# A change to a kernel

A Trainium2 kernel in raw Bass. Each change is traced through the code before it is run; then its result is given, and at the end why.

## The inputs

The reference program's inputs, by name, type and shape:

~~~text
dense_ctx: float32 [1024, 16]
ids: int32 [1024, 32]
tbl_0: float32 [12500, 32]
tbl_1: float32 [1000, 32]
tbl_2: float32 [1250, 32]
tbl_3: float32 [125000, 32]
tbl_4: float32 [1250, 32]
tbl_5: float32 [125000, 32]
tbl_6: float32 [1000, 32]
tbl_7: float32 [12500, 32]
tbl_8: float32 [125000, 32]
tbl_9: float32 [1250, 32]
tbl_10: float32 [12500, 32]
tbl_11: float32 [1250, 32]
tbl_12: float32 [1000, 32]
tbl_13: float32 [1250, 32]
tbl_14: float32 [1000, 32]
tbl_15: float32 [125000, 32]
tbl_16: float32 [1250, 32]
tbl_17: float32 [1250, 32]
tbl_18: float32 [1250, 32]
tbl_19: float32 [12500, 32]
tbl_20: float32 [1000, 32]
tbl_21: float32 [1000, 32]
tbl_22: float32 [1250, 32]
tbl_23: float32 [1000, 32]
tbl_24: float32 [1250, 32]
tbl_25: float32 [1000, 32]
tbl_26: float32 [125000, 32]
tbl_27: float32 [1250, 32]
tbl_28: float32 [125000, 32]
tbl_29: float32 [12500, 32]
tbl_30: float32 [1250, 32]
tbl_31: float32 [12500, 32]
W_top1: float32 [272, 512]
b_top1: float32 [512]
W_top2: float32 [512, 256]
b_top2: float32 [256]
W_top3: float32 [256, 1]
L0_rec_filter_0: float32 [1, 1024, 128]
L0_rec_filter_1: float32 [1, 4096, 128]
~~~

## The kernel

This version passes the check below. Lines that stand in the diff are not repeated here, as marked.

~~~python
import concourse.bass as bass
from concourse import mybir
from contextlib import ExitStack
F32 = mybir.dt.float32
F32R = mybir.dt.float32r
U32 = mybir.dt.uint32
ALU = mybir.AluOpType
ACT = mybir.ActivationFunctionType
AX = mybir.AxisListType
P = 128
BATCH, FIELDS, DIM = 1024, 32, 32
TILES = BATCH // P
N1, N2 = 128, 128
DENSE = 16
HID1, HID2 = 512, 256
STEPS = 4
GROUPS = TILES * DIM // STEPS
GROUPS_PER_TILE = DIM // STEPS
# ... lines 19 to 35 stand in the diff
def flat(g):
    return g[0] * 2 + g[1]
def is_first(g):
    return isinstance(g[0], int) and flat(g) == 0
def tile_of(group, most=TILES - 1):
    tile = group >> 3
# ... lines 42 to 47 stand in the diff
        def sb(name, shape, dt=F32):
            return ctx.enter_context(nc.sbuf_tensor(name, shape, dt))
        def pb(name):
            return ctx.enter_context(nc.psum_tensor(name, [P, 512], F32))
        def sem(name):
            return ctx.enter_context(nc.semaphore(name))
        ids_sb = sb("ids_sb", [P, TILES, FIELDS], mybir.dt.int32)
        index = sb("index", [P, 2, FIELDS], mybir.dt.int32)
        emb = sb("emb", [P, 2, FIELDS, DIM])
        emb_d = emb[:, :, :, :].rearrange("p t f d -> p t d f")
# ... lines 58 to 63 stand in the diff
        w0_sum = sb("w0_sum", [P, CHUNKS, N1])
        w0_hi = sb("w0_hi", [P, CHUNKS, N1], F32R)
        w0_lo = sb("w0_lo", [P, CHUNKS, N1], F32R)
        w1_hi = sb("w1_hi", [P, FIELDS * N2], F32R)
# ... lines 68 to 80 stand in the diff
        wt3 = sb("wt3", [P, HID2 // P])
        bt1 = sb("bt1", [P, HID1 // P])
# ... lines 83 to 92 stand in the diff
        gv_ps = [pb(f"gv_ps{i}") for i in range(RING_V)]
        tail_ps = [zt_ps, c_ps, *gs_ps, *gv_ps]
        ids_in = sem("ids_in")
        w0_in = sem("w0_in")
        w1_in = sem("w1_in")
        mlp_in = sem("mlp_in")
        out_done = sem("out_done")
        ident_ready = sem("ident_ready")
        index_ready = sem("index_ready")
        gathered = sem("gathered")
        w0_zeroed = sem("w0_zeroed")
        w0_summed = sem("w0_summed")
        w0_hi_ready = sem("w0_hi_ready")
        w0_ready = sem("w0_ready")
        w1_hi_ready = sem("w1_hi_ready")
        w1_ready = sem("w1_ready")
        xe_ready = sem("xe_ready")
        xs_ready = sem("xs_ready")
        z_ready = sem("z_ready")
        zt_ready = sem("zt_ready")
        z_hi_ready = sem("z_hi_ready")
        z_lo_ready = sem("z_lo_ready")
        chunk_done = sem("chunk_done")
        p_hi_ready = sem("p_hi_ready")
        p_lo_ready = sem("p_lo_ready")
        sum1_done = sem("sum1_done")
        gs_ready = sem("gs_ready")
# ... lines 120 to 130 stand in the diff
        h1_ready = sem("h1_ready")
        m2_done = sem("m2_done")
        h2_ready = sem("h2_ready")
        m3_done = sem("m3_done")
        y_ready = sem("y_ready")
        PAIRS_LOOPED = GROUPS // 2 - 1
        block = ctx.enter_context(nc.Block())
# ... lines 138 to 152 stand in the diff
            sp.dma_start(wt1[:, 0:2, :], w_top1[0:2 * P, :].rearrange("(a p) n -> p a n", p=P)).then_inc(mlp_in, 16)
            sp.dma_start(wt1[0:DENSE, 2, :], w_top1[2 * P:2 * P + DENSE, :]).then_inc(mlp_in, 16)
            sp.dma_start(wt2[:, :, :], w_top2.rearrange("(a p) n -> p a n", p=P)).then_inc(mlp_in, 16)
            sp.dma_start(wt3[:, :], w_top3).then_inc(mlp_in, 16)
            sp.dma_start(bt1[:, :], b_top1).then_inc(mlp_in, 16)
            sp.dma_start(bt2[:, :], b_top2).then_inc(mlp_in, 16)
            sp.wait_ge(y_ready, 2)
            sp.dma_start(out.rearrange("b n -> n b"), y_sb[:, :]).then_inc(out_done, 16)
            sp.wait_ge(out_done, 16)
        MLP_IN = 7 * 16
        @block.gpsimd
        def _(pool):
            def take_index(tile, buf, after):
                if after is not None:
                    pool.wait_ge(gathered, after)
                pool.tensor_copy(index[:, buf, :], ids_sb[:, bass.ds(tile, 1), :].rearrange("p a f -> p (a f)"))\
                    .then_inc(index_ready, 1)
            def gather(field, buf):
                pool.indirect_dma_start(
# ... lines 172 to 193 stand in the diff
                    for gt in range(GROUPS_PER_TILE):
                        if more and gt == 0:
                            tile = pair * 2 + odd
# ... lines 197 to 209 stand in the diff
            for field in range(FIELDS):
                gather(field, 0)
            pool.memset(ident[:, :], 0.0).then_inc(ident_ready, 1)
# ... lines 213 to 229 stand in the diff
                act.wait_ge(gathered, tile_of(flat(g)) * (FIELDS * 16) + FIELDS * 16)
            def copy_xe(g):
                tile, d = tile_of(flat(g)), (flat(g) & (GROUPS_PER_TILE - 1)) * STEPS
                src = emb_d[:, bass.ds(tile & 1, 1), bass.ds(d, STEPS), :].rearrange("p a d f -> p (a d) f")
                act.activation(xe[:, :, 0:FIELDS], src, ACT.Copy).then_inc(xe_ready, 1)
                act.activation(xe[:, :, FIELDS:XE], src[:, :, 0:XE - FIELDS], ACT.Copy).then_inc(xe_ready, 1)
            def copy_xs(g, buf):
                tile, d = tile_of(flat(g)), (flat(g) & (GROUPS_PER_TILE - 1)) * STEPS
# ... lines 238 to 259 stand in the diff
                nxt, par = later(g, 1), g[1]
                act.wait_ge(xs_ready, count(1, g, 0))
                for s in range(SLOTS):
                    if prepare and s == XE_SLOT:
                        act.wait_ge(z_ready, count(1, nxt, 0))
# ... lines 265 to 278 stand in the diff
                        copy_xs(nxt, 1 - par)
            act.wait_ge(w0_summed, 1)
            act.activation(w0_hi[:, :, :], w0_sum[:, :, :], ACT.Copy).then_inc(w0_hi_ready, 1)
            act.wait_ge(w1_in, 16)
            act.activation(w1_hi[:, :], w1_sb, ACT.Copy).then_inc(w1_hi_ready, 1)
            zero = (0, 0)
            wait_xe(zero)
            copy_xe(zero)
            copy_xs(zero, 0)
            act.wait_ge(z_ready, 1)
            copy_xe((0, 1))
            for k in range(CHUNKS):
                high(zero, k, k % 2)
            relu_high(zero, 0)
            act.wait_ge(w1_ready, 1)
            with act.Fori(0, PAIRS_LOOPED) as pair:
                for par in range(2):
                    period((pair, par), True, True)
            period((PAIRS_LOOPED, 0), True, False)
            period((PAIRS_LOOPED, 1), False, False)
            act.wait_ge(t_ready, 4)
            for a in range(2):
                act.activation(h0[:, 1, a * 512:(a + 1) * 512], tail_ps[a][:, :], ACT.Copy).then_inc(h0_ready, 1)
                act.activation(h0[0:DENSE, 2, a * 512:(a + 1) * 512], tail_ps[2 + a][0:DENSE, :], ACT.Copy)\
                    .then_inc(h0_ready, 1)
            for o in range(HID1 // P):
                for a in range(2):
                    act.wait_ge(m1_done, o * 2 + a + 1)
                    act.activation(h1[:, o, a * 512:(a + 1) * 512], tail_ps[4 + (o * 2 + a) % 4][:, :], ACT.Relu,
                                   bias=bt1[:, o:o + 1]).then_inc(h1_ready, 1)
            for o in range(HID2 // P):
                for a in range(2):
                    act.wait_ge(m2_done, o * 2 + a + 1)
                    act.activation(h2[:, o, a * 512:(a + 1) * 512], tail_ps[o * 2 + a][:, :], ACT.Relu,
                                   bias=bt2[:, o:o + 1]).then_inc(h2_ready, 1)
            for a in range(2):
                act.wait_ge(m3_done, a + 1)
# ... lines 316 to 332 stand in the diff
                                         in1=p_hi[:, buf, :].bitcast(F32), op0=ALU.max, op1=ALU.subtract)\
                    .then_inc(p_lo_ready, 1)
                if not (is_first(g)):
                    dve.wait_ge(sum1_done, count(1, g, -1))
# ... lines 337 to 375 stand in the diff
                            if s == LO_SLOT[k]:
# ... lines 377 to 430 stand in the diff
        @block.tensor
        def _(pe):
            def transpose_chunk(g, k):
                if k == 0:
# ... lines 435 to 459 stand in the diff
                pe.matmul(to, hi, w_lo, start=False, stop=False)
                pe.matmul(to, lo, w_hi, start=False, stop=True).then_inc(ready, 1)
            def period(g, layer1):
                nxt, par = later(g, 1), g[1]
                pe.wait_ge(p_lo_ready, count(1, g, 0))
                for s in range(SLOTS):
                    if layer1:
                        for k in range(CHUNKS):
                            if s == M_SLOT[k]:
                                multiply_chunk(nxt, k, ((1 - par) * CHUNKS + k) % 2)
                            if s == T_SLOT[k]:
                                transpose_chunk(nxt, k)
                    g_bank(g, s)
            pe.wait_ge(ident_ready, 2)
            for k in range(CHUNKS):
                transpose_chunk((0, 0), k)
                if k == 0:
                    pe.wait_ge(w0_ready, 1)
                multiply_chunk((0, 0), k, k % 2)
            pe.wait_ge(w1_ready, 1)
            with pe.Fori(0, PAIRS_LOOPED) as pair:
                for par in range(2):
# ... lines 482 to 493 stand in the diff
                                        ident[:, :])
                last.then_inc(t_ready, 1)
            pe.wait_ge(h0_ready, 5)
            for o in range(HID1 // P):
                for a in range(2):
                    i = o * 2 + a
                    if i >= 4:
                        pe.wait_ge(h1_ready, i - 3)
                    cols = slice(a * 512, (a + 1) * 512)
                    to = tail_ps[4 + i % 4][:, :]
                    pe.matmul(to, wt1[:, 0, o * P:(o + 1) * P], h0[:, 0, cols], start=True, stop=False)
                    pe.matmul(to, wt1[:, 1, o * P:(o + 1) * P], h0[:, 1, cols], start=False, stop=False)
                    pe.matmul(to, wt1[0:DENSE, 2, o * P:(o + 1) * P], h0[0:DENSE, 2, cols], start=False, stop=True)\
                        .then_inc(m1_done, 1)
            pe.wait_ge(h1_ready, 8)
            for o in range(HID2 // P):
                for a in range(2):
                    for k in range(HID1 // P):
                        last = pe.matmul(tail_ps[o * 2 + a][:, :], wt2[:, k, o * P:(o + 1) * P],
                                         h1[:, k, a * 512:(a + 1) * 512], start=(k == 0), stop=(k == HID1 // P - 1))
                    last.then_inc(m2_done, 1)
            pe.wait_ge(h2_ready, 4)
            for a in range(2):
                for k in range(HID2 // P):
                    last = pe.matmul(tail_ps[4 + a][0:1, :], wt3[:, k:k + 1], h2[:, k, a * 512:(a + 1) * 512],
                                     start=(k == 0), stop=(k == HID2 // P - 1))
                last.then_inc(m3_done, 1)
def kernel(**inputs):
    import numpy as np
    import concourse.bacc as bacc
    from concourse.bass_utils import run_bass_kernel_spmd
    nc = bacc.Bacc("TRN2", target_bir_lowering=False, num_devices=1)
    arrays = {}
    def dram(name, a):
        a = np.ascontiguousarray(a)
        arrays[name] = a
        return nc.dram_tensor(name, a.shape, mybir.dt.from_np(a.dtype), kind="ExternalInput").ap()
    w0 = np.asarray(inputs["L0_rec_filter_0"])[0]
    pairs = [(h, (h + k) % FIELDS) for k in range(OFFSETS) for h in range(FIELDS)][:PAIRS]
    ids = dram("ids", inputs["ids"])
    dense = dram("dense_ctx", inputs["dense_ctx"])
    tables = [dram(f"tbl_{f}", inputs[f"tbl_{f}"]) for f in range(FIELDS)]
    w_top1, w_top2 = dram("W_top1", inputs["W_top1"]), dram("W_top2", inputs["W_top2"])
    b_top1, b_top2, w_top3 = (
        dram(n, np.asarray(inputs[n]).reshape(-1, P).T) for n in ("b_top1", "b_top2", "W_top3"))
    w0_a = dram("w0_a", w0[np.array([h * FIELDS + m for h, m in pairs])])
    w0_b = dram("w0_b", w0[np.array([m * FIELDS + h for h, m in pairs])])
    w1 = dram("w1", np.asarray(inputs["L0_rec_filter_1"])[0])
    out = nc.dram_tensor("y", (BATCH, 1), F32, kind="ExternalOutput").ap()
    dlrm_tower(nc, ids, dense, tables, w_top1, b_top1, w_top2, b_top2, w_top3, w0_a, w0_b, w1, out)
    r = run_bass_kernel_spmd(nc, [arrays], core_ids=[0])
    return r.results[0]["y"]
~~~

## The check

Each version is built for the chip and then run in the instruction-level simulator with its race detector on. The run must end, and the outputs must be finite and agree with the reference within bounds. A version can fail by a data race, a semaphore race, a deadlock, NaN or inf, wrong values, a read of memory that it has not written, or a refusal by the build. The simulator fills memory that was never written with NaN and refuses most reads of bytes that still belong to an earlier tile. The race detector takes semaphore waits and drains, with what follows from them, as order. Queue order serves between TensorE's matmuls and transposes, except in the row-tile case below; on another engine it does not order a compute instruction's write after an earlier compute instruction's read, whatever the distance. It also counts as data races, when nothing orders them, two engines on one PSUM bank and 32-partition quadrant, reads included; two matmuls from different row tiles of one tiling mode into one bank and quadrant; and two Pool instructions in which different Q7 cores both read or both write the same 16 partitions, the cores being counted from each operand's start partition. A wait on an engine's compute instruction covers its earlier compute instructions. Most reads of SBUF or PSUM bytes last written under another tensor's name are refused, padding included.

## Change 1, to the kernel above

~~~diff
--- before.py
+++ after.py
@@ -19,17 +19,22 @@
 COLS = STEPS * P
 OFFSETS = FIELDS // 2 + 1
 PAIRS = FIELDS * (FIELDS // 2) + FIELDS // 2
-CHUNKS = -(-PAIRS // P)
-ZCOLS = CHUNKS * P
+FULL = FIELDS * (FIELDS // 2) // P
+CHUNKS = FULL + 1
+ORDER = [0, 1, 2, 4, 3]
+ZCOLS = FULL * P
 XE = FIELDS + FIELDS // 2
 BANKS = FIELDS * N2 // 512
 HPB = 512 // N2
 SLOTS = STEPS * BANKS
-HALF = SLOTS // 2
-HSTEP = BANKS // 2
+PATTERN = ["SVSSVSVS", "VSVSVSVS"] * (STEPS // 2)
+OWNER = "".join(PATTERN)
+S_BANKS, V_BANKS = OWNER.count("S"), OWNER.count("V")
+S_MOST = max(p.count("S") for p in PATTERN)
 RING_S, RING_V = 2, 4
 V_AHEAD = RING_V * HPB
-GATHERS_BY = [6, 6, 6, 6, 6, 2, 0, 0]
+TREE = [p.count("S") - 2 for p in PATTERN]
+GATHERS_BY = [5, 5, 5, 6, 6, 5, 0, 0]
 def count(per_group, g, event):
     pair, odd = g
     return pair * (2 * per_group) + (odd * per_group + event + 1)
@@ -42,6 +47,8 @@
     return tile if isinstance(tile, int) else tile.with_bounds(min_val=0, max_val=most)
 def later(g, n):
     return (g[0], g[1] + n)
+def own(s):
+    return OWNER[:s].count(OWNER[s]), OWNER[s - s % BANKS:s].count(OWNER[s])
 def dlrm_tower(nc, ids, dense, tables, w_top1, b_top1, w_top2, b_top2, w_top3, w0_a, w0_b, w1, out):
     ctx = ExitStack()
     with ctx:
@@ -58,6 +65,7 @@
         xe = sb("xe", [P, STEPS, XE])
         xs = sb("xs", [P, 2, STEPS, FIELDS])
         z = sb("z", [P, STEPS, ZCOLS])
+        z_far = sb("z_far", [P, STEPS * FIELDS])
         z_hi = sb("z_hi", [P, 2, COLS], F32R)
         z_lo = sb("z_lo", [P, 2, COLS], F32R)
         w0_sb = sb("w0_sb", [P, 2, CHUNKS, N1])
@@ -68,13 +76,13 @@
         w1_lo = sb("w1_lo", [P, FIELDS * N2], F32R)
         p_hi = sb("p_hi", [P, 2, COLS], F32R)
         p_lo = sb("p_lo", [P, 2, COLS], F32R)
-        scaled = sb("scaled", [P, 2, HSTEP * 512])
-        part_s = sb("part_s", [P, 2, N2])
-        part_v = sb("part_v", [P, 2, N2])
-        both_v = sb("both_v", [P, N2])
-        cur2 = sb("cur2", [P, N2])
+        scaled = sb("scaled", [P, 2, S_MOST * 512])
+        part_s = sb("part_s", [P, 2, STEPS, 2, N2])
+        part_v = sb("part_v", [P, 2, STEPS, 2, N2])
+        parts = sb("parts", [P, STEPS, 2, N2])
+        cur2 = sb("cur2", [P, STEPS, N2])
         sum1 = sb("sum1", [P, TILES, COLS])
-        sum2 = sb("sum2", [P, TILES + 1, N2])
+        sum2 = sb("sum2", [P, TILES + 1, STEPS * N2])
         ident = sb("ident", [P, P])
         wt1 = sb("wt1", [P, 3, HID1])
         wt2 = sb("wt2", [P, HID1 // P, HID2])
@@ -83,10 +91,12 @@
         bt2 = sb("bt2", [P, HID2 // P])
         dense_sb = sb("dense_sb", [P, TILES, DENSE])
         h0 = sb("h0", [P, 3, BATCH])
-        h1 = sb("h1", [P, HID1 // P, BATCH])
-        h2 = sb("h2", [P, HID2 // P, BATCH])
         y_sb = sb("y_sb", [1, BATCH])
-        w1_sb = scaled[:, :, :].rearrange("p a n -> p (a n)")
+        z2 = sb("z2", [P, TILES, N2])
+        flat_scaled = scaled[:, :, :].rearrange("p a n -> p (a n)")
+        w1_sb = flat_scaled[:, 0:FIELDS * N2]
+        h1 = flat_scaled[:, 0:HID1 // P * BATCH].rearrange("p (o b) -> p o b", b=BATCH)
+        h2 = z[:, :, :].rearrange("p c k -> p (c k)").rearrange("p (o b) -> p o b", b=BATCH)
         zt_ps = pb("zt_ps")
         c_ps = pb("c_ps")
         gs_ps = [pb(f"gs_ps{i}") for i in range(RING_S)]
@@ -120,11 +130,12 @@
         gv_ready = sem("gv_ready")
         gs_free = sem("gs_free")
         added = sem("added")
-        both_ready = sem("both_ready")
-        part_s_ready = sem("part_s_ready")
         tree = sem("tree")
+        folded = sem("folded")
+        parts_ready = sem("parts_ready")
         cur2_ready = sem("cur2_ready")
         sum2_done = sem("sum2_done")
+        z2_ready = sem("z2_ready")
         t_ready = sem("t_ready")
         h0_ready = sem("h0_ready")
         m1_done = sem("m1_done")
@@ -138,15 +149,16 @@
         @block.sync
         def _(sp):
             sp.dma_start(ids_sb[:, :, :], ids.rearrange("(t p) f -> p t f", p=P)).then_inc(ids_in, 16)
-            full = (CHUNKS - 1) * P
             sp.wait_ge(w0_zeroed, 1)
-            sp.dma_start(w0_sb[:, 0, 0:CHUNKS - 1, :],
-                         w0_a[0:full, :].rearrange("(c p) n -> p c n", p=P)).then_inc(w0_in, 16)
-            sp.dma_start(w0_sb[0:PAIRS - full, 0, CHUNKS - 1, :], w0_a[full:PAIRS, :]).then_inc(w0_in, 16)
+            sp.dma_start(w0_sb[:, 0, 0:FULL, :],
+                         w0_a[0:ZCOLS, :].rearrange("(c p) n -> p c n", p=P)).then_inc(w0_in, 16)
             sp.dma_start(w0_sb[FIELDS:P, 1, 0, :], w0_b[FIELDS:P, :]).then_inc(w0_in, 16)
-            sp.dma_start(w0_sb[:, 1, 1:CHUNKS - 1, :],
-                         w0_b[P:full, :].rearrange("(c p) n -> p c n", p=P)).then_inc(w0_in, 16)
-            sp.dma_start(w0_sb[0:PAIRS - full, 1, CHUNKS - 1, :], w0_b[full:PAIRS, :]).then_inc(w0_in, 16)
+            sp.dma_start(w0_sb[:, 1, 1:FULL, :],
+                         w0_b[P:ZCOLS, :].rearrange("(c p) n -> p c n", p=P)).then_inc(w0_in, 16)
+            for c in range(STEPS):
+                rows = slice(c * FIELDS, c * FIELDS + PAIRS - ZCOLS)
+                sp.dma_start(w0_sb[rows, 0, FULL, :], w0_a[ZCOLS:PAIRS, :]).then_inc(w0_in, 16)
+                sp.dma_start(w0_sb[rows, 1, FULL, :], w0_b[ZCOLS:PAIRS, :]).then_inc(w0_in, 16)
             sp.dma_start(w1_sb.rearrange("p (h n) -> p h n", n=N2),
                          w1.rearrange("(h m) n -> m h n", m=N1)).then_inc(w1_in, 16)
             sp.dma_start(dense_sb[:, :, :], dense.rearrange("(t p) k -> p t k", p=P)).then_inc(mlp_in, 16)
@@ -172,22 +184,25 @@
                     out=emb[:, buf, field, :], out_offset=None, in_=tables[field],
                     in_offset=bass.IndirectOffsetOnAxis(ap=index[:, buf, field:field + 1].bitcast(U32), axis=0),
                 ).then_inc(gathered, 16)
-            def add_up(pair, step):
-                n = pair * (2 * GROUPS_PER_TILE * STEPS) + step
-                buf = step % 2
-                pool.wait_ge(gs_free, n * HSTEP + HSTEP + RING_S)
-                pool.tensor_tensor(scaled[:, buf, 0:1024], scaled[:, buf, 0:1024], scaled[:, buf, 1024:2048],
-                                   ALU.add).then_inc(tree, 1)
-                pool.wait_ge(tree, n * 3 + 1)
-                pool.tensor_tensor(scaled[:, buf, 0:512], scaled[:, buf, 0:512], scaled[:, buf, 512:1024],
-                                   ALU.add).then_inc(tree, 1)
-                pool.wait_ge(tree, n * 3 + 2)
-                pool.tensor_tensor(scaled[:, buf, 0:256], scaled[:, buf, 0:256], scaled[:, buf, 256:512],
-                                   ALU.add).then_inc(tree, 1)
-                pool.wait_ge(tree, n * 3 + 3)
-                pool.wait_ge(cur2_ready, n + 1)
-                pool.tensor_tensor(part_s[:, buf, :], scaled[:, buf, 0:128], scaled[:, buf, 128:256],
-                                   ALU.add).then_inc(part_s_ready, 1)
+            def add_up(pair, group, c):
+                g = pair * (2 * GROUPS_PER_TILE) + group
+                buf, banks = scaled[:, c % 2, :], PATTERN[c].count("S")
+                here = g * S_BANKS + RING_S + sum(p.count("S") for p in PATTERN[:c])
+                done = g * sum(TREE) + sum(TREE[:c])
+                pool.wait_ge(gs_free, here + 4)
+                pool.tensor_tensor(buf[:, 0:1024], buf[:, 0:1024], buf[:, 1024:2048], ALU.add).then_inc(tree, 1)
+                pool.wait_ge(tree, done + 1)
+                pool.tensor_tensor(buf[:, 0:512], buf[:, 0:512], buf[:, 512:1024], ALU.add).then_inc(tree, 1)
+                for b in range(4, banks):
+                    pool.wait_ge(gs_free, here + b + 1)
+                    pool.wait_ge(tree, done + b - 2)
+                    pool.tensor_tensor(buf[:, 0:512], buf[:, 0:512], buf[:, b * 512:(b + 1) * 512],
+                                       ALU.add).then_inc(tree, 1)
+                if c == 0:
+                    pool.wait_ge(parts_ready, g + 1)
+                pool.wait_ge(tree, done + banks - 2)
+                to = part_s[:, group % 2, c, :, :].rearrange("p a n -> p (a n)")
+                pool.tensor_tensor(to, buf[:, 0:256], buf[:, 256:512], ALU.add).then_inc(folded, 1)
             def two_tiles(pair, last):
                 for odd in range(2):
                     more = not (last and odd)
@@ -197,13 +212,13 @@
                             pool.wait_ge(xs_ready, tile * GROUPS_PER_TILE + 1)
                             take_index(tile + 1, 1 - odd, tile * (FIELDS * 16) + FIELDS * 16)
                             pool.wait_ge(index_ready, tile + 2)
-                        add_up(pair, (odd * GROUPS_PER_TILE + gt) * STEPS)
+                        add_up(pair, odd * GROUPS_PER_TILE + gt, 0)
                         if more:
                             at = sum(GATHERS_BY[:gt])
                             for field in range(at, at + GATHERS_BY[gt]):
                                 gather(field, 1 - odd)
                         for c in range(1, STEPS):
-                            add_up(pair, (odd * GROUPS_PER_TILE + gt) * STEPS + c)
+                            add_up(pair, odd * GROUPS_PER_TILE + gt, c)
             pool.wait_ge(ids_in, 16)
             take_index(0, 0, None)
             pool.wait_ge(index_ready, 1)
@@ -213,17 +228,18 @@
             pool.wait_ge(ident_ready, 1)
             pool.affine_select(out=ident[:, :], in_=ident[:, :], compare_op=ALU.not_equal, fill=1.0,
                                base=0, pattern=[[-1, P]], channel_multiplier=1).then_inc(ident_ready, 1)
-            pool.memset(part_s[:, :, :], 0.0).then_inc(part_s_ready, 2)
+            pool.memset(part_s[:, :, :, :, :], 0.0).then_inc(folded, 2)
             with pool.Fori(0, TILES // 2 - 1) as pair:
                 two_tiles(pair, False)
             two_tiles(TILES // 2 - 1, True)
-        T_SLOT = [1 + 5 * k for k in range(CHUNKS)]
+        T_SLOT = [0, 5, 10, 15, 19]
         HI_SLOT = T_SLOT
-        LO_SLOT = [2 + 5 * k for k in range(CHUNKS)]
-        M_SLOT = [5 + 5 * k for k in range(CHUNKS)]
-        P_HI_SLOT, P_LO_SLOT = 26, 27
-        XE_SLOT, XS_SLOT = 8, 16
-        Z_SLOT = [23, 25, 29, 31]
+        LO_SLOT = [t + 1 for t in T_SLOT]
+        M_SLOT = [5, 10, 15, 19, 23]
+        P_HI_SLOT, P_LO_SLOT = 24, 25
+        XE_SLOT, XS_SLOT = 18, 9
+        Z_SLOT = [28, 31]
+        JOIN_SLOT = [12, 13, 14]
         @block.scalar
         def _(act):
             def wait_xe(g):
@@ -238,22 +254,25 @@
                 src = emb_d[:, bass.ds(tile & 1, 1), bass.ds(d, STEPS), :].rearrange("p a d f -> p (a d) f")
                 act.activation(xs[:, buf, :, :], src, ACT.Copy).then_inc(xs_ready, 1)
             def high(g, k, buf):
+                cols = P if ORDER[k] == FULL else COLS
                 act.wait_ge(zt_ready, count(CHUNKS, g, k))
                 if not (is_first(g) and k < 2):
                     act.wait_ge(chunk_done, count(CHUNKS, g, k - 2))
-                act.activation(z_hi[:, buf, :], zt_ps[:, :], ACT.Copy).then_inc(z_hi_ready, 1)
+                act.activation(z_hi[:, buf, 0:cols], zt_ps[:, 0:cols], ACT.Copy).then_inc(z_hi_ready, 1)
             def relu_high(g, buf):
                 act.wait_ge(chunk_done, count(CHUNKS, g, CHUNKS - 1))
                 act.activation(p_hi[:, buf, :], c_ps[:, :], ACT.Relu).then_inc(p_hi_ready, 1)
-            def scale_bank(g, c, q):
-                i = c * HSTEP + q
-                act.wait_ge(gs_ready, count(HALF, g, i))
-                if q == 0:
-                    act.wait_ge(part_s_ready, count(STEPS, g, c))
+            def scale_bank(g, s):
+                c, q = s // BANKS, s % BANKS
+                i, at = own(s)
+                if at == 0:
+                    act.wait_ge(folded, count(STEPS, g, c))
+                act.wait_ge(gs_ready, count(S_BANKS, g, i))
+                bank = gs_ps[(g[1] % 2 * S_BANKS + i) % RING_S]
                 for j in range(HPB):
-                    h = 2 * q * HPB + j
-                    last = act.activation(scaled[:, c % 2, (q * HPB + j) * N2:(q * HPB + j + 1) * N2],
-                                          gs_ps[i % RING_S][:, j * N2:(j + 1) * N2], ACT.Copy,
+                    h = q * HPB + j
+                    last = act.activation(scaled[:, c % 2, (at * HPB + j) * N2:(at * HPB + j + 1) * N2],
+                                          bank[:, j * N2:(j + 1) * N2], ACT.Copy,
                                           scale=xs[:, g[1] % 2, c, h:h + 1])
                 last.then_inc(gs_free, 1)
             def period(g, layer1, prepare):
@@ -265,14 +284,14 @@
                         wait_xe(later(g, 2))
                     if layer1:
                         if s == XS_SLOT:
-                            act.wait_ge(added, V_AHEAD + count(HALF * HPB, g, -1))
+                            act.wait_ge(added, V_AHEAD + count(V_BANKS * HPB, g, -1))
                         for k in range(CHUNKS):
                             if s == HI_SLOT[k]:
                                 high(nxt, k, ((1 - par) * CHUNKS + k) % 2)
                         if s == P_HI_SLOT:
                             relu_high(nxt, 1 - par)
-                    if s % 2 == 0:
-                        scale_bank(g, s // BANKS, s % BANKS // 2)
+                    if OWNER[s] == "S":
+                        scale_bank(g, s)
                     if prepare and s == XE_SLOT:
                         copy_xe(later(g, 2))
                     if layer1 and s == XS_SLOT:
@@ -316,17 +335,21 @@
                 act.activation(y_sb[:, a * 512:(a + 1) * 512], tail_ps[4 + a][0:1, :], ACT.Copy).then_inc(y_ready, 1)
         @block.vector
         def _(dve):
-            def products(c):
-                row = xe[:, c, 0:FIELDS]
+            def products(half):
+                row = xe[:, 2 * half, 0:FIELDS]
                 part = row.ap[0]
-                here = bass.AP(row.tensor, row.offset, [part, [0, OFFSETS], [1, FIELDS]])
-                beyond = bass.AP(row.tensor, row.offset, [part, [1, OFFSETS], [1, FIELDS]])
-                to = z[:, c, 0:OFFSETS * FIELDS].rearrange("p (k h) -> p k h", h=FIELDS)
+                here = bass.AP(row.tensor, row.offset, [part, [XE, 2], [0, OFFSETS - 1], [1, FIELDS]])
+                beyond = bass.AP(row.tensor, row.offset, [part, [XE, 2], [1, OFFSETS - 1], [1, FIELDS]])
+                to = z[:, 2 * half:2 * half + 2, :].rearrange("p c (k h) -> p c k h", h=FIELDS)
                 return dve.tensor_tensor(to, here, beyond, ALU.mult)
+            def far_products():
+                return dve.tensor_tensor(z_far[:, :].rearrange("p (c h) -> p c h", h=FIELDS),
+                                         xe[:, :, 0:FIELDS], xe[:, :, FIELDS // 2:XE], ALU.mult)
             def low(g, k, buf):
+                cols = P if ORDER[k] == FULL else COLS
                 dve.wait_ge(z_hi_ready, count(CHUNKS, g, k))
-                dve.tensor_tensor(z_lo[:, buf, :], zt_ps[:, :], z_hi[:, buf, :].bitcast(F32), ALU.subtract)\
-                    .then_inc(z_lo_ready, 1)
+                dve.tensor_tensor(z_lo[:, buf, 0:cols], zt_ps[:, 0:cols], z_hi[:, buf, 0:cols].bitcast(F32),
+                                  ALU.subtract).then_inc(z_lo_ready, 1)
             def relu_low(g, buf):
                 dve.wait_ge(p_hi_ready, count(1, g, 0))
                 dve.scalar_tensor_tensor(out=p_lo[:, buf, :], in0=c_ps[:, :], scalar=0.0,
@@ -337,39 +360,48 @@
                 total = sum1[:, bass.ds(tile_of(flat(g)), 1), :].rearrange("p a n -> p (a n)")
                 dve.scalar_tensor_tensor(out=total, in0=c_ps[:, :], scalar=0.0, in1=total,
                                          op0=ALU.max, op1=ALU.add).then_inc(sum1_done, 1)
-            def scale_and_add(g, c, q):
-                i = c * HSTEP + q
-                dve.wait_ge(gv_ready, count(HALF, g, i))
+            def scale_and_add(g, s):
+                c, q = s // BANKS, s % BANKS
+                i, at = own(s)
+                dve.wait_ge(gv_ready, count(V_BANKS, g, i))
+                bank = gv_ps[(g[1] % 2 * V_BANKS + i) % RING_V]
                 for j in range(HPB):
-                    n, h = q * HPB + j, (2 * q + 1) * HPB + j
-                    src, run = gv_ps[i % RING_V][:, j * N2:(j + 1) * N2], part_v[:, n % 2, :]
+                    h = q * HPB + j
+                    src, run = bank[:, j * N2:(j + 1) * N2], part_v[:, g[1] % 2, c, j % 2, :]
                     by = xs[:, g[1] % 2, c, h:h + 1]
-                    if n < 2:
-                        if n == 0:
-                            dve.wait_ge(both_ready, count(STEPS, g, c))
+                    if at == 0 and j < 2:
                         op = dve.tensor_scalar(run, src, by, None, ALU.mult)
                     else:
-                        dve.wait_ge(added, V_AHEAD + count(HALF * HPB, g, c * HSTEP * HPB + n - 2))
+                        dve.wait_ge(added, V_AHEAD + count(V_BANKS * HPB, g, i * HPB + j - 2))
                         op = dve.scalar_tensor_tensor(out=run, in0=src, scalar=by, in1=run,
                                                       op0=ALU.mult, op1=ALU.add)
                     op.then_inc(added, 1)
-            def join(g, c):
-                dve.wait_ge(added, V_AHEAD + count(HALF * HPB, g, (c + 1) * HSTEP * HPB - 1))
-                dve.wait_ge(cur2_ready, count(STEPS, g, c) + 1)
-                dve.tensor_tensor(both_v[:, :], part_v[:, 0, :], part_v[:, 1, :], ALU.add).then_inc(both_ready, 1)
-            def finish(g, c):
-                dve.wait_ge(both_ready, count(STEPS, g, c))
-                dve.wait_ge(part_s_ready, count(STEPS, g, c) + 1)
-                dve.wait_ge(sum2_done, count(STEPS, g, c))
-                dve.tensor_tensor(cur2[:, :], both_v[:, :], part_s[:, (c + 1) % 2, :], ALU.add).then_inc(cur2_ready, 1)
-                dve.wait_ge(cur2_ready, count(STEPS, g, c) + 1)
-                tile = tile_of(flat(g) + (GROUPS_PER_TILE if c else GROUPS_PER_TILE - 1), TILES)
-                total = sum2[:, bass.ds(tile, 1), :].rearrange("p a n -> p (a n)")
-                dve.scalar_tensor_tensor(out=total, in0=cur2[:, :], scalar=0.0, in1=total,
-                                         op0=ALU.max, op1=ALU.add).then_inc(sum2_done, 1)
+            def join(g, stage):
+                buf = (g[1] + 1) % 2
+                if stage == 0:
+                    dve.wait_ge(folded, count(STEPS, g, 0) + 1)
+                    dve.wait_ge(added, V_AHEAD + count(V_BANKS * HPB, g, -1))
+                    dve.tensor_tensor(parts[:, :, :, :], part_v[:, buf, :, :, :], part_s[:, buf, :, :, :],
+                                      ALU.add).then_inc(parts_ready, 1)
+                if stage == 1:
+                    dve.wait_ge(parts_ready, count(1, g, 0) + 1)
+                    dve.tensor_tensor(cur2[:, :, :], parts[:, :, 0, :], parts[:, :, 1, :], ALU.add)\
+                        .then_inc(cur2_ready, 1)
+                if stage == 2:
+                    dve.wait_ge(cur2_ready, count(1, g, 0))
+                    dve.wait_ge(sum2_done, count(1, g, 0))
+                    tile = tile_of(flat(g) + GROUPS_PER_TILE - 1, TILES)
+                    total = sum2[:, bass.ds(tile, 1), :].rearrange("p a n -> p (a n)")
+                    dve.scalar_tensor_tensor(out=total, in0=cur2[:, :, :].rearrange("p c n -> p (c n)"), scalar=0.0,
+                                             in1=total, op0=ALU.max, op1=ALU.add).then_inc(sum2_done, 1)
+            def prepare_products(g):
+                dve.wait_ge(xe_ready, count(2, g, 1))
+                if not is_first(g):
+                    dve.wait_ge(zt_ready, count(CHUNKS, g, -1))
             def period(g, layer1, prepare):
                 nxt, par = later(g, 1), g[1]
                 dve.wait_ge(xs_ready, count(1, g, 0))
+                dve.wait_ge(parts_ready, count(1, g, 0))
                 for s in range(SLOTS):
                     if layer1:
                         for k in range(CHUNKS):
@@ -377,54 +409,48 @@
                                 low(nxt, k, ((1 - par) * CHUNKS + k) % 2)
                         if s == P_LO_SLOT:
                             relu_low(nxt, 1 - par)
-                    if prepare:
-                        for c in range(STEPS):
-                            if s == Z_SLOT[c]:
-                                if c == 0:
-                                    dve.wait_ge(xe_ready, count(2, later(g, 2), 1))
-                                    dve.wait_ge(zt_ready, count(CHUNKS, nxt, CHUNKS - 1))
-                                last = products(c)
-                                if c == STEPS - 1:
-                                    last.then_inc(z_ready, 1)
-                    c, q = s // BANKS, s % BANKS // 2
-                    if s % BANKS == BANKS - 1:
-                        finish(g, c)
-                    if s % 2:
-                        scale_and_add(g, c, q)
-                    if s % BANKS == BANKS - 1:
-                        join(g, c)
+                    if prepare and s == Z_SLOT[0]:
+                        prepare_products(later(g, 2))
+                        products(0)
+                        far_products()
+                    if prepare and s == Z_SLOT[1]:
+                        products(1).then_inc(z_ready, 1)
+                    for stage in range(3):
+                        if s == JOIN_SLOT[stage]:
+                            join(g, stage)
+                    if OWNER[s] == "V":
+                        scale_and_add(g, s)
             dve.memset(w0_sb[:, :, :, :], 0.0).then_inc(w0_zeroed, 1)
-            dve.memset(z[:, :, OFFSETS * FIELDS:ZCOLS], 0.0).then_inc(gs_free, RING_S)
-            dve.memset(part_v[:, :, :], 0.0).then_inc(added, V_AHEAD)
-            dve.memset(sum1[:, :, :], 0.0)
-            dve.memset(cur2[:, :], 0.0).then_inc(cur2_ready, 1)
+            dve.memset(part_v[:, :, :, :, :], 0.0).then_inc(added, V_AHEAD)
+            dve.memset(parts[:, :, :, :], 0.0).then_inc(parts_ready, 1)
+            dve.memset(sum1[:, :, :], 0.0).then_inc(gs_free, RING_S)
             dve.memset(sum2[:, :, :], 0.0).then_inc(sum2_done, 1)
-            dve.memset(both_v[:, :], 0.0).then_inc(both_ready, 1)
-            dve.wait_ge(w0_in, 5 * 16)
+            dve.wait_ge(w0_in, (3 + 2 * STEPS) * 16)
             dve.tensor_tensor(w0_sum[:, :, :], w0_sb[:, 0, :, :], w0_sb[:, 1, :, :], ALU.add).then_inc(w0_summed, 1)
             dve.wait_ge(w0_hi_ready, 1)
             dve.tensor_tensor(w0_lo[:, :, :], w0_sum[:, :, :], w0_hi[:, :, :].bitcast(F32), ALU.subtract)\
                 .then_inc(w0_ready, 1)
             dve.wait_ge(w1_hi_ready, 1)
             dve.tensor_tensor(w1_lo[:, :], w1_sb, w1_hi[:, :].bitcast(F32), ALU.subtract).then_inc(w1_ready, 1)
-            dve.wait_ge(xe_ready, 2)
-            for c in range(STEPS):
-                last = products(c)
-            last.then_inc(z_ready, 1)
-            for k in range(CHUNKS):
-                low((0, 0), k, k % 2)
-            relu_low((0, 0), 0)
-            dve.wait_ge(xe_ready, 4)
-            dve.wait_ge(zt_ready, CHUNKS)
-            for c in range(STEPS):
-                last = products(c)
-            last.then_inc(z_ready, 1)
+            for g in ((0, 0), (0, 1)):
+                prepare_products(g)
+                products(0)
+                far_products()
+                products(1).then_inc(z_ready, 1)
+                if is_first(g):
+                    for k in range(CHUNKS):
+                        low(g, k, k % 2)
+                    relu_low(g, 0)
             with dve.Fori(0, PAIRS_LOOPED) as pair:
                 for par in range(2):
                     period((pair, par), True, True)
             period((PAIRS_LOOPED, 0), True, False)
             period((PAIRS_LOOPED, 1), False, False)
-            finish((PAIRS_LOOPED, 1), STEPS)
+            for stage in range(3):
+                join((PAIRS_LOOPED, 2), stage)
+            dve.wait_ge(sum2_done, GROUPS + 2)
+            dve.tensor_reduce(z2[:, :, :], sum2[:, 1:TILES + 1, :].rearrange("p t (c n) -> p t n c", n=N2),
+                              AX.X, ALU.add).then_inc(z2_ready, 1)
             dve.wait_ge(sum1_done, GROUPS)
             dve.tensor_reduce(h0[:, 0, :].rearrange("p (t b) -> p t b", b=P),
                               sum1[:, :, :].rearrange("p t (c b) -> p t b c", b=P), AX.X, ALU.add).then_inc(h0_ready, 1)
@@ -435,25 +461,35 @@
                     pe.wait_ge(z_ready, count(1, g, 0))
                 if not (is_first(g) and k == 0):
                     pe.wait_ge(z_lo_ready, count(CHUNKS, g, k - 1))
-                for c in range(STEPS):
-                    last = pe.transpose(zt_ps[:, c * P:(c + 1) * P], z[:, c, k * P:(k + 1) * P], ident[:, :])
+                if ORDER[k] == FULL:
+                    last = pe.transpose(zt_ps[:, 0:P], z_far[:, :], ident[:, :])
+                else:
+                    for c in range(STEPS):
+                        last = pe.transpose(zt_ps[:, c * P:(c + 1) * P], z[:, c, ORDER[k] * P:(ORDER[k] + 1) * P],
+                                            ident[:, :])
                 last.then_inc(zt_ready, 1)
             def multiply_chunk(g, k, buf):
-                if k == 0 and not (is_first(g)):
+                if k == 0 and not is_first(g):
                     pe.wait_ge(sum1_done, count(1, g, -1))
                 pe.wait_ge(z_lo_ready, count(CHUNKS, g, k))
-                pe.matmul(c_ps[:, :], w0_hi[:, k, :], z_hi[:, buf, :], start=(k == 0), stop=False)
-                pe.matmul(c_ps[:, :], w0_hi[:, k, :], z_lo[:, buf, :], start=False, stop=False)
-                pe.matmul(c_ps[:, :], w0_lo[:, k, :], z_hi[:, buf, :], start=False, stop=(k == CHUNKS - 1))\
-                    .then_inc(chunk_done, 1)
+                for n, (w, x) in enumerate(((w0_hi, z_hi), (w0_hi, z_lo), (w0_lo, z_hi))):
+                    if ORDER[k] == FULL:
+                        for c in range(STEPS):
+                            rows = slice(c * FIELDS, (c + 1) * FIELDS)
+                            last = pe.matmul(c_ps[:, c * P:(c + 1) * P], w[rows, FULL, :], x[rows, buf, 0:P],
+                                             start=False, stop=False)
+                    else:
+                        last = pe.matmul(c_ps[:, :], w[:, ORDER[k], :], x[:, buf, :],
+                                         start=(k == 0 and n == 0), stop=(k == CHUNKS - 1 and n == 2))
+                last.then_inc(chunk_done, 1)
             def g_bank(g, s):
-                c, q, i = s // BANKS, s % BANKS, s // 2
-                ready, ring = (gv_ready, gv_ps) if s % 2 else (gs_ready, gs_ps)
-                if s % 2:
-                    pe.wait_ge(added, count(HALF * HPB, g, (i + 1) * HPB - 1))
+                c, q, (i, _) = s // BANKS, s % BANKS, own(s)
+                if OWNER[s] == "V":
+                    pe.wait_ge(added, count(V_BANKS * HPB, g, (i + 1) * HPB - 1))
+                    to, ready = gv_ps[(g[1] % 2 * V_BANKS + i) % RING_V][:, :], gv_ready
                 else:
-                    pe.wait_ge(gs_free, count(HALF, g, i))
-                to = ring[i % len(ring)][:, :]
+                    pe.wait_ge(gs_free, count(S_BANKS, g, i))
+                    to, ready = gs_ps[(g[1] % 2 * S_BANKS + i) % RING_S][:, :], gs_ready
                 hi, lo = (p[:, g[1] % 2, c * P:(c + 1) * P] for p in (p_hi, p_lo))
                 w_hi, w_lo = (w[:, q * 512:(q + 1) * 512] for w in (w1_hi, w1_lo))
                 pe.matmul(to, hi, w_hi, start=True, stop=False)
@@ -482,12 +518,12 @@
                     period((pair, par), True)
             period((PAIRS_LOOPED, 0), True)
             period((PAIRS_LOOPED, 1), False)
-            pe.wait_ge(sum2_done, GROUPS * STEPS + 2)
-            pe.wait_ge(gs_free, GROUPS * HALF + RING_S)
+            pe.wait_ge(z2_ready, 1)
+            pe.wait_ge(gs_free, GROUPS * S_BANKS + RING_S)
             pe.wait_ge(mlp_in, MLP_IN)
             for a in range(2):
                 for t in range(4):
-                    last = pe.transpose(tail_ps[a][:, t * P:(t + 1) * P], sum2[:, 1 + a * 4 + t, :], ident[:, :])
+                    last = pe.transpose(tail_ps[a][:, t * P:(t + 1) * P], z2[:, a * 4 + t, :], ident[:, :])
                 last.then_inc(t_ready, 1)
                 for t in range(4):
                     last = pe.transpose(tail_ps[2 + a][0:DENSE, t * P:(t + 1) * P], dense_sb[:, a * 4 + t, :],
~~~

### Trace

1. The hunks, in order.
- Constants: `FULL`=4, `CHUNKS`=5, `ORDER`=[0,1,2,4,3], `ZCOLS`=512, `S_BANKS`=18, `V_BANKS`=14, `S_MOST`=5, `TREE`=[3,2,3,2]; `GATHERS_BY` sums to 32.
- `own(s)`: index of a bank among its owner's banks.
- New `z_far` [128,128].
- `scaled`, `part_s`, `part_v`, `cur2`, `sum2` grow; `parts` is new.
- `z2` is new; `h1` becomes a view of `scaled`, `h2` a view of `z`.
- Semaphores `folded`, `parts_ready`, `z2_ready` replace `both_ready`, `part_s_ready`.
- Sync: chunk 4 of `w0_sb` is loaded four times, at partitions 0, 32, 64, 96; `w0_in`.
- Pool: `add_up` rewritten on `gs_free`, `tree`, `parts_ready`, `folded`; its callers; the `part_s` memset; slot tables.
- Scalar: `high` copies 128 columns for the far chunk; `scale_bank` and `period` follow `OWNER`.
- Vector: `products` in halves, `far_products`, `low`, `scale_and_add`, three-stage `join`, memsets, prologue, the `z2` reduce.
- Tensor: transpose of `z_far` into `zt_ps`; 32-row matmuls into `c_ps`; `g_bank` rings; tail waits.

2. Space. Bytes per partition: `sum2` +13824, `scaled` +4096, `z` −2048, `h1` and `h2` −24576, `part_s` and `part_v` +7168 each, `parts` less `both_v` +3584, `cur2` +1536, `z2` +4096, `z_far` +512. Net +15360. The printed shapes add to about 191,500 bytes, near 187 KiB, some 20 KiB below the roughly 208 KiB usable. PSUM still holds 1+1+2+4 = 8 banks.

3. Weights. Does `w0_in` match? Three DMAs stand before the loop and 2×4 inside: 11, and DVE waits `(3 + 2 * STEPS) * 16` = 176. `PAIRS - ZCOLS` = 528−512 = 16, so rows c·32..c·32+15 of chunk 4 are loaded. Rows c·32+16..c·32+31 keep the zero of `dve.memset(w0_sb[:, :, :, :], 0.0)`, which `sp.wait_ge(w0_zeroed, 1)` orders before the loads.

4. Products. `here` and `beyond` have free dims [2,16,32]; the largest column of `beyond` is 15+31 = 46, inside `XE`=48. `far_products` reads `xe[:, :, 16:48]` and fills all 128 columns of `z_far`, column c·32+h. `products(1).then_inc(z_ready, 1)` comes last, and a wait on it covers `products(0)` and `far_products`. The rewrite for group 1 waits `zt_ready` ≥ `count(5,(0,1),-1)` = 5, the last transpose of group 0. Every byte the transposes read is written under its own name, with both directions ordered.

5. The far chunk up to the matmul. At k=3, `ORDER[3]` = 4 = `FULL`. PE waits `z_lo_ready` ≥ 3, then `pe.transpose(zt_ps[:, 0:P], z_far[:, :], ident[:, :])`. `high` waits `zt_ready` ≥ 4 and `chunk_done` ≥ 2 and writes `z_hi[:, 1, 0:128]`; `low` waits `z_hi_ready` ≥ 4. Partition c·32+h of `z_hi` now holds offset-16 products of step c, matching the weight rows of step 3. The layout is consistent.

6. The far matmuls. After `pe.wait_ge(z_lo_ready, count(CHUNKS, g, k))` = 4 the loop issues `pe.matmul(c_ps[:, c * P:(c + 1) * P], w[rows, FULL, :], x[rows, buf, 0:P], start=False, stop=False)`:
- n=0, c=0: operands on partitions 0–31, output columns 0–127.
- n=0, c=1: partitions 32–63, columns 128–255.
- n=0, c=2: partitions 64–95, columns 256–383.
- n=0, c=3: partitions 96–127, columns 384–511.
- n=1 and n=2 repeat this, twelve matmuls in all.

Are the operands legal? The Trainium skill, "TensorE: Matmul & The Clock Gate", takes the row tile from the operands' start partition, one of 0, 32, 64, 96, and says such K=32 slices run concurrently. So these are four different row tiles of one 32-row mode. Whether float32r operands are barred from row tiling, the Trainium skill does not say.

Is the accumulation sound? The k=0, n=0 matmul has `start=True` and writes the whole bank, so the written-bits are set and `start=False` adds.

Where do the outputs land? `c_ps` is [128,512] fp32, 2 KiB per partition, one bank. Each output covers 128 partitions, all four quadrants. The Trainium skill, "PSUM — Partial Sum Buffer", states that different row tiles may not access one bank at the same time, that software must synchronise them, and that two such writes into one bank and quadrant raise the collision error.

Is there a wait between them? None: the only increment is `last.then_inc(chunk_done, 1)` after all twelve, and the only wait precedes the first. Queue order does not serve across row tiles. The pair c=0, c=1 at n=0 is an unordered access to one bank and quadrant, disjoint columns notwithstanding. It occurs in the PE prologue, group 0, k=3, on every schedule.

7. Is the prologue reached without a stall? PE needs `ident_ready` 2, `z_ready` 1, `w0_ready` 1. DVE reaches `products` after `w1_hi_ready` and `xe_ready` 2, both issued by Scalar before its `z_ready` wait. `high` for k=2 waits `chunk_done` 1, which PE gives before transposing k=1. No cycle stands ahead of k=3.

8. Pool counts. `gs_free` starts at 2. For g=0, c=0: `here`=2, wait 6, the fourth S bank; b=4 waits `gs_free` 7 and `tree` 2; the fold waits `tree` 3 = `TREE[0]`. For c=1: `here`=7, wait 11, `done`=3, final wait 5. For g=63, c=3: `here` = 1134+2+14 = 1150, wait 1154 = 64·18+2, the last value. `folded` starts at 2, fold n leaves n+3; `scale_bank` waits 4g+c+1, the fold two steps back on the same `scaled` half. These agree.

9. Join. `parts_ready` starts at 1 and stage 0 of period g leaves g+2 after reading half (g+1)%2. Pool's `parts_ready` ≥ g+1 and DVE's `count(1, g, 0)` both guard the rewrite of half g%2. Stage 0 waits `folded` ≥ 4g+2, the last fold of group g−1. Its overwrite of `parts` follows the previous period's `cur2_ready` wait; the overwrite of `cur2` follows the `parts_ready` wait, which covers earlier DVE work. `sum2_done` ends at 1+64+1 = 66 = `GROUPS + 2`.

10. Rings and `xs`. 2·14 = 28 divides by 4 and 18 by 2, so ring indices carry across trips. PE waits `added` ≥ 56g+4i+4, equal to 16+56g+4(i−4)+4, the release of bank i−4. `copy_xs` at slot 9 follows `scale_bank` of slot 9, whose `folded` ≥ 4g+2 lies after Scalar's last `xs` read of group g−1.

11. Tail views. `h1` writes follow `m1_done`, hence `z2_ready`, hence `folded` 258, Pool's last read of `scaled`. `h2` is 2048 columns of `z`, written after `m2_done`, past the last transpose. Both keep their tensors' names.

12. Weighing. Counts, space and first reads close. The one fault found is the row-tiled group of step 6, certain on every schedule and met before any loop. A build refusal of the 32-row float32r matmul would come earlier, but no printed line or rule shows one. The forecast is a data race on the `c_ps` bank between matmuls of different row tiles.

Verdict before the run: it fails with a data race (chance of passing: 5 in 100).

### Result

The version failed with a data race.

~~~text
PsumBankConflict: PSUM bank conflict (core 0): PE WRITE(c_ps) and the earlier PE WRITE(c_ps) both use PSUM bank 1, partitions 0-31, and nothing orders them: the earlier instruction is PE instruction #23 and engine PE is only synchronized with PE instructions through #22. PSUM collision: two Tensor Engine matmuls from different row tiles (stationary operands at SBUF partitions 0 and 32, tiling mode 32x128) write the same PSUM bank quadrant (partitions 0-127 and 0-127) without ordering. The PE array runs different row tiles of one tiling mode concurrently; on trn2 this is NRT error 1004 (PSUM_COLLISION) at 4 or more fp32 columns per matmul and silently wrong sums at 1-2 columns.
Prior Instruction I-3816 :  PE Matmult wait:S[z_lo_ready]>=4 out=[dt.float32@c_ps_set:[[512, 128], [1, 128]]] in=[dt.float32r@z_hi_set+512:[[1024, 32], [1, 128]], dt.float32r@w0_hi_set+512:[[640, 32], [1, 128]]] start_tensor_calc=False stop_tensor_calc=False tile_size=(32, 128) tile_position=(0, 0) 
Current Instruction I-3817 :  PE Matmult out=[dt.float32@c_ps_set+128:[[512, 128], [1, 128]]] in=[dt.float32r@z_hi_set+33280:[[1024, 32], [1, 128]], dt.float32r@w0_hi_set+20992:[[640, 32], [1, 128]]] start_tensor_calc=False stop_tensor_calc=False tile_size=(32, 128) tile_position=(32, 0) 
~~~

## Trying a fix

Step 6 found it: I-3816 and I-3817 are its pair c=0, c=1 at n=0, tile positions (0, 0) and (32, 0), both writing `c_ps` in bank 1; the order known ends at #22, before instruction #23. Each change of row tile in this group needs a wait or an explicit drain.

~~~diff
--- before.py
+++ after.py
@@ -137,4 +137,5 @@
         sum2_done = sem("sum2_done")
         z2_ready = sem("z2_ready")
+        far_done = sem("far_done")
         t_ready = sem("t_ready")
         h0_ready = sem("h0_ready")
@@ -473,11 +474,17 @@
                     pe.wait_ge(sum1_done, count(1, g, -1))
                 pe.wait_ge(z_lo_ready, count(CHUNKS, g, k))
-                for n, (w, x) in enumerate(((w0_hi, z_hi), (w0_hi, z_lo), (w0_lo, z_hi))):
-                    if ORDER[k] == FULL:
-                        for c in range(STEPS):
-                            rows = slice(c * FIELDS, (c + 1) * FIELDS)
+                terms = ((w0_hi, z_hi), (w0_hi, z_lo), (w0_lo, z_hi))
+                if ORDER[k] == FULL:
+                    for c in range(STEPS):
+                        rows = slice(c * FIELDS, (c + 1) * FIELDS)
+                        if c > 0:
+                            pe.wait_ge(far_done, count(STEPS - 1, g, c - 1))
+                        for w, x in terms:
                             last = pe.matmul(c_ps[:, c * P:(c + 1) * P], w[rows, FULL, :], x[rows, buf, 0:P],
                                              start=False, stop=False)
-                    else:
+                        if c < STEPS - 1:
+                            last.then_inc(far_done, 1)
+                else:
+                    for n, (w, x) in enumerate(terms):
                         last = pe.matmul(c_ps[:, :], w[:, ORDER[k], :], x[:, buf, :],
                                          start=(k == 0 and n == 0), stop=(k == CHUNKS - 1 and n == 2))
~~~

With `c` outermost, the three matmuls of a row tile stay in queue order, and each of the three changes of tile waits for the last matmul before it. `far_done` rises by 3 a group, matching `count(STEPS - 1, g, c - 1)`; the fourth tile still gives `chunk_done`. No SBUF or PSUM is added. The next group is ordered through `sum1_done`. A later fault in the rewritten joins or tail could still show, though their counts close. Chance of passing: 87 in 100.

The patched version passed the check.

The run confirms that the three `far_done` waits a group order the four row tiles of `c_ps`, and that the joins and the tail pass the check; the patched version was not run on a chip. The patch cures the fault. It gives up the overlap of different row tiles in the far chunk, and keeps the 32-row matmuls and the packed `z_far`. The two hunks were tested only together.

## Why change 1 failed

The rule that decides the case stands in the message and in the Trainium skill, "PSUM — Partial Sum Buffer", which agree: different row tiles of one tiling mode may not write one bank and quadrant at once, and software must order them.

Before the change, `w0_hi[:, k, :]` and `z_hi[:, buf, :]` took all 128 rows, so no row tiles arose in this loop and queue order served.

A chip would meet the fault too: each matmul writes 128 fp32 columns, above the 4 at which both sources report error 1004 (not run on a chip here).

The trace in hindsight. The forecast was right, and step 6 decided it. The result settles the doubt of steps 6 and 12: the build accepted the 32-row float32r matmul, printed with `tile_size=(32, 128)`. It also confirms step 7, since the run reached k=3. The patched version leaves the code of steps 8 to 11 untouched and passes the check. Step 2's total took its shapes from printed lines, the diff's context among them.

To carry over. When a change slices a matmul's operands to start at partitions 0, 32, 64, 96, check whether the outputs share a PSUM bank and quadrant, since disjoint columns and queue order do not separate row tiles. Such a group can then be cured by a bank for each row tile, by a wait or a drain at each change of row tile, or by full 128-row operands with zero-padded weights, among other ways.
